# A change to a kernel

A Trainium2 kernel in raw Bass. Each change is traced through the code before it is run; then its result is given, and at the end why.

## The inputs

From the reference program:

~~~python
kernel_name = 'mk_decoder_preln_d1_seqx_r4_f9e012'
~~~

The reference program's inputs, by name, type and shape:

~~~text
x: float32 [1, 2048, 256]
ctx_1024: float32 [1, 1601, 256]
mask_BxSxS2_bf1: bool [1, 2048, 1601]
L0_attn_Wq: float32 [256, 256]
L0_attn_bq: float32 [256]
L0_attn_Wv: float32 [256, 256]
L0_attn_bv: float32 [256]
L0_attn_anomaly_matrix: float32 [256, 256]
L0_xattn_Wq: float32 [256, 256]
L0_xattn_Wkv: float32 [256, 512]
L0_xattn_Wo: float32 [256, 256]
L0_ffn_W1: float32 [4, 256, 1024]
L0_ffn_b1: float32 [4, 1024]
L0_ffn_W2: float32 [4, 1024, 256]
L0_ffn_b2: float32 [4, 256]
L0_ffn_Wg: float32 [256, 4]
L0_ffn_bg: float32 [4]
~~~

## The kernel

This version passes the check below. Parts that the changes do not touch are left out, as marked.

~~~python
from contextlib import ExitStack
import numpy as np
import concourse.bass as bass
from concourse import mybir
ALU = mybir.AluOpType
ACT = mybir.ActivationFunctionType
AX = mybir.AxisListType
F32 = mybir.dt.float32
F32R = mybir.dt.float32r
F16 = mybir.dt.float16
BF16 = mybir.dt.bfloat16
U8 = mybir.dt.uint8
I32 = mybir.dt.int32
U32 = mybir.dt.uint32
P = 128
N = 2048
D = 256
C = D // P
T = N // P
M = 1601
H = 4
HD = D // H
KB = 402
MP = 4 * KB
MC = -(-M // P)
MLAST = M - (MC - 1) * P
NB = N // 512
E = 4
DF = 1024
FC = DF // P
EPS = 1e-5
PAD_BIAS = -3.38e38
MAX_CAP = 3.0e38
MASKED = 3.4e38
REGION = N + P
SPARE = E * REGION
REC = D + 4
BLOCKS = T + E - 1
XROWS = SPARE + E * P
V_TOP = 4096.0
XHALF = 2 * 512
RING = 4
NOBODY = 65536.0
NG = -(-MC // 4)
XG = [range(4 * g, min(4 * g + 4, MC)) for g in range(NG)]
BANKS = {("x", 2, 2): 0, ("x", 2, 3): 1, ("xn",): 2, ("x", 3, 0): 0, ("xq",): 2, ("qs",): 2,
# ... lines 47 to 50 left out
def stage_of(use):
    if use[0] in ("s", "sum"):
        return 0
    if use[0] in ("xn", "xq", "qs") or (use[0] == "x" and (use[1] < 2 or use[1:] in ((2, 0), (2, 1)))):
        return 1
    return 2
def build(nc, io):
    with ExitStack() as ctx:
        emit(nc, io, ctx)
def emit(nc, io, ctx):
    def sb(name, shape, dt, on=None):
        return (on or ctx).enter_context(nc.sbuf_tensor(name, shape, dt))
    def sem(name):
        return ctx.enter_context(nc.semaphore(name))
    u_dram = nc.dram_tensor("u_dram", [T, P, 2 * C, P], F32, kind="Internal").ap()
    rows_dram = nc.dram_tensor("rows_dram", [XROWS, REC], F32, kind="Internal").ap()
    scores = ctx.enter_context(nc.psum_tensor("scores", [P, 4, 512], F32))
    flip = ctx.enter_context(nc.psum_tensor("flip", [P, 3, 512], F32))
    self_out = flip[:, 2, :]
    cross_out = ctx.enter_context(nc.psum_tensor("cross_out", [P, 512], F32))
    ident = sb("ident", [P, P], F32)
# ... lines 72 to 101 left out
    w_stage = sb("w_stage", [P, 2, C * DF], F32, ffn)
# ... lines 103 to 116 left out
    keep = ctx.enter_context(ExitStack())
# ... lines 118 to 129 left out
    v_tmp = sb("v_tmp", [P, 2, D], F32, pro)
    stats_pro = sb("stats_pro", [P, T, 6], F32, pro)
    mv_pro = sb("mv_pro", [P, T, 2], F32, pro)
    var_eps = sb("var_eps", [P, T], F32, pro)
    rstd_pro = sb("rstd_pro", [P, T], F32, pro)
    std_pro = sb("std_pro", [P, T], F32, pro)
    norm_eps = sb("norm_eps", [P, T], F32, pro)
    norm_inv = sb("norm_inv", [P, T], F32, pro)
    row_scale = sb("row_scale", [P, T], F32, pro)
    bq_col = sb("bq_col", [P, C], F32, pro)
    bv_row = sb("bv_row", [P, D], F32, pro)
    pro.close()
    keys_cross = sb("keys_cross", [P, 2, H, MP], F32R, keep)
    vals_cross = sb("vals_cross", [P, MC, H, 2, HD], F16, keep)
    pro2 = ExitStack()
    w2_raw = sb("w2_raw", [P, 4, C, D], F32, pro2)
    wk_dup = sb("wk_dup", [P, 2, C, H, 2, HD], F32R, pro2)
    wv_cross = sb("wv_cross", [P, 2, C, D], F32R, pro2)
    ctx_raw = sb("ctx_raw", [P, C, KB], F32, pro2)
    ctx_t = sb("ctx_t", [P, 2, C, MP], F32R, pro2)
    v_f32 = sb("v_f32", [P, MC, D], F32, pro2)
    v_max = sb("v_max", [P, 2, 4], F32, pro2)
    v_top = sb("v_top", [P, 2], F32, pro2)
    pro2.close()
    loop = ExitStack()
    u_tile = sb("u_tile", [P, 2 * C, P], F32R, loop)
    x_tile = sb("x_tile", [P, D], F32, loop)
    exp_self = sb("exp_self", [P, N], F32, loop)
    ps_self = sb("ps_self", [P, 4, 2, 512], F32R, loop)
    mask_tile = sb("mask_tile", [P, M], U8, loop)
    mask_bias = sb("mask_bias", [P, MP], BF16, loop)
    exp_cross = sb("exp_cross", [P, 2, MP], F32, loop)
    ps_cross = sb("ps_cross", [P, 4, 2, 512], F16, loop)
    x1 = sb("x1", [P, D], F32, loop)
    x1_old = sb("x1_old", [P, D], F32, loop)
    xn = sb("xn", [P, D], F32, loop)
    xt = sb("xt", [P, 2, C, P], F32R, loop)
    qs = sb("qs", [P, H, 2, HD], F32R, loop)
    qt = sb("qt", [P, H, P], F32R, loop)
    o_tile = sb("o_tile", [P, H, HD], F32, loop)
    ot = sb("ot", [P, 2, C, P], F32R, loop)
    xn3 = sb("xn3", [P, D], F32, loop)
    x3t = sb("x3t", [P, C, P], F32, loop)
    bs1 = sb("bs1", [P, 6], F32, loop)
    mv1 = sb("mv1", [P, 2], F32, loop)
    rs1 = sb("rs1", [P, 2], F32, loop)
    bs3 = sb("bs3", [P, 6], F32, loop)
    mv3 = sb("mv3", [P, 2], F32, loop)
    rs3 = sb("rs3", [P, 2], F32, loop)
    norm_col = sb("norm_col", [P, 1], F32, loop)
    smax = sb("smax", [P, NB], F32, loop)
# ... lines 181 to 226 left out
    cross_k_hi = sem("cross_k_hi")
    cross_k_lo = sem("cross_k_lo")
# ... lines 229 to 247 left out
    self_p_lo = sem("self_p_lo")
    self_p_used = sem("self_p_used")
    norm_ready = sem("norm_ready")
    coef_step = sem("coef_step")
    x1_ready = sem("x1_ready")
    stats1 = sem("stats1")
    rstd1 = sem("rstd1")
    xn_ready = sem("xn_ready")
    xn_flipped = sem("xn_flipped")
    xt_hi = sem("xt_hi")
    xt_lo = sem("xt_lo")
    q_ready = sem("q_ready")
    qs_hi = sem("qs_hi")
    qs_lo = sem("qs_lo")
    q_flipped = sem("q_flipped")
    qt_ready = sem("qt_ready")
    bias_ready = sem("bias_ready")
    cross_scores_ready = sem("cross_scores_ready")
    cross_max_half = sem("cross_max_half")
    cross_max_ready = sem("cross_max_ready")
    cross_exp_ready = sem("cross_exp_ready")
    cross_flipped = sem("cross_flipped")
    cross_p_hi = sem("cross_p_hi")
    cross_p_lo = sem("cross_p_lo")
    cross_p_used = sem("cross_p_used")
    o_summed = sem("o_summed")
    o_step = sem("o_step")
    o_ready = sem("o_ready")
# ... lines 276 to 279 left out
    x2_ready = sem("x2_ready")
# ... lines 281 to 310 left out
    w_loaded = [sem("w_loaded_even"), sem("w_loaded_odd")]
# ... lines 312 to 333 left out
    f_stored = sem("f_stored")
    def bank(use):
        return BANKS[use]
    GROUPS = N // 512
    def value_chunks(n):
        return range(MC * n // (2 * H), MC * (n + 1) // (2 * H))
    block = ctx.enter_context(nc.Block())
    CONSTANTS = 15
    MIDDLE = 5
    def run_pipeline(eng, body):
        for j in (0, 1, 2):
            body(j, j)
        with eng.Fori(3, T - 1) as j:
            body(j, MIDDLE)
        for j in (T - 1, T, T + 1):
            body(j, j)
    def run_blocks(eng, body):
        for b in range(RING + 1):
            body(b, b)
        with eng.Fori(RING + 1, BLOCKS - 1 - RING, RING) as b:
            for n in range(RING):
                body(b + n, RING + 1 + n)
        for b in (BLOCKS - 2, BLOCKS - 1, BLOCKS):
            body(b, b)
    @block.sync
    def _(sp):
# ... lines 360 to 363 left out
        for g in range(1, 4):
            sp.dma_start(x_all[:, 4 * g:4 * g + 4, :], x_rows[:, 4 * g:4 * g + 4, :]).then_inc(x_rows_loaded[g], 16)
        sp.dma_start(bq_col[:, :], io["bq"].rearrange("(c p) -> p c", p=P), allow_slow_non_contiguous=True).then_inc(biases_loaded, 16)
        sp.dma_start(bv_row[:, :], bass.AP(io["bv"].tensor, 0, [[0, P], [1, D]])).then_inc(biases_loaded, 16)
        sp.dma_start(bg_row[:, :], bass.AP(io["bg"].tensor, 0, [[0, P], [1, E]])).then_inc(biases_loaded, 16)
# ... lines 369 to 374 left out
        def store_u(g):
            sp.wait_ge(u_lo_ready, C * (g + 1))
            sp.wait_ge(u_hi_ready, C * (g + 1))
            sp.dma_start(u_dram[4 * g:4 * g + 4].rearrange("t p c s -> p t c s"), u_out[:, :, :, :].bitcast(F32)).then_inc(u_stored, 16)
# ... lines 379 to 389 left out
        def loads_a(t):
            sp.dma_start(u_tile[:, :, :].bitcast(F32), u_dram[bass.ds(t, 1), :, :, :].rearrange("a p c s -> p (a c) s")).then_inc(u_loaded, 16)
        def loads_x(t):
            sp.dma_start(x_tile[:, :], io["x"][bass.ds(t * P, P), :]).then_inc(x_loaded, 16)
        def loads_m(t):
            sp.dma_start(mask_tile[:, :], io["mask"][bass.ds(t * P, P), :]).then_inc(mask_loaded, 16)
# ... lines 396 to 399 left out
        def body(j, k):
            if 1 <= k <= T - 1:
                sp.wait_ge(bias_ready, j)
                loads_m(j)
            if k < T - 1:
                sp.wait_ge(scores_ready, 4 * j + 4)
                loads_a(j + 1)
                sp.wait_ge(x1_ready, j + 1)
                loads_x(j + 1)
# ... lines 409 to 428 left out
        def load_rows(b, k):
            if k >= 1:
                sp.wait_ge(rows_loaded, 16 * b)
            row = sp.value_load(table[0:1, 0, bass.ds(b, 1)], min_val=0, max_val=XROWS - P)
            sp.dma_start(rows[:, k % RING, :], rows_dram[bass.ds(row, P), :]).then_inc(rows_loaded, 16)
        for b in range(2):
            load_rows(b, b)
        def blocks(b, k):
            if k < BLOCKS - 2:
                if k >= 2:
                    sp.wait_ge(f_base, b - 1)
                    sp.wait_ge(f_who, b - 1)
                load_rows(b + 2, k + 2)
# ... lines 442 to 444 left out
    def _(pool):
        pool.memset(ident[:, :], 0.0).then_inc(constants_set, 1)
        pool.memset(below[:, :], 1.0).then_inc(constants_set, 1)
        pool.memset(ones[:, :], 1.0).then_inc(constants_set, 1)
        pool.memset(minus_half[:, :], -0.5).then_inc(constants_set, 1)
        pool.memset(plus_half[:, :], 0.5).then_inc(constants_set, 1)
        pool.iota(token[:, :], pattern=[[0, 1]], base=0, channel_multiplier=1,
                  allow_small_or_imprecise_dtypes=True).then_inc(constants_set, 1)
        pool.iota(expert_w[:, :], pattern=[[-1, E]], base=E, channel_multiplier=0,
                  allow_small_or_imprecise_dtypes=True).then_inc(constants_set, 1)
# ... lines 455 to 464 left out
        pool.iota(block_no[:, 1, :], pattern=[[P, BLOCKS]], base=0, channel_multiplier=0,
                  allow_small_or_imprecise_dtypes=True).then_inc(constants_set, 1)
        pool.wait_ge(constants_set, 2)
        pool.affine_select(out=ident[:, :], in_=ident[:, :], compare_op=ALU.not_equal, fill=1.0, base=0,
# ... lines 469 to 473 left out
        for g in range(4):
            cols = slice(4 * g, 4 * g + 4)
            pool.wait_ge(pro_var_ready, g + 1)
            pool.tensor_tensor(rstd_pro[:, cols], var_eps[:, cols], minus_half[:, cols], ALU.pow).then_inc(pro_powers, 1)
            pool.tensor_tensor(std_pro[:, cols], mv_pro[:, cols, 1], plus_half[:, cols], ALU.pow).then_inc(pro_powers, 1)
        pool.wait_ge(v_max_part, 4)
        pool.partition_all_reduce(v_max[:, 1, :], v_max[:, 0, :], P, bass.bass_isa.ReduceOp.max).then_inc(v_pool_step, 1)
        pool.wait_ge(prologue_done, 3)
        pool.memset(mask_bias[:, M:MP], PAD_BIAS).then_inc(padding_set, 1)
        pool.memset(pads[:, :], 0.0).then_inc(padding_set, 1)
        pool.wait_ge(padding_set, 2)
# ... lines 485 to 536 left out
        def blocks(b, k):
            def norm(b, k):
                pool.wait_ge(f_eps, b + 1)
                pool.tensor_tensor(rs_f[:, 1:2], rs_f[:, 0:1], minus_half[:, 0:1], ALU.pow).then_inc(f_rstd, 1)
                if k >= RING:
                    pool.wait_ge(f_stored, 16 * (b - RING + 1))
                pool.wait_ge(rows_loaded, 16 * (b + 1))
                pool.tensor_copy(who[:, k % RING, :], rows[:, k % RING, D:D + 1]).wait_op(constants_set, CONSTANTS, "sem-ge").then_inc(f_who, 1)
# ... lines 545 to 549 left out
            if k >= 1:
# ... lines 551 to 554 left out
                pool.indirect_dma_start(out=io["out"][:, :],
                                        out_offset=bass.IndirectOffsetOnAxis(ap=who[:, (k - 1) % RING, 0:1], axis=0),
                                        in_=out_f[:, (k - 1) % 2, :], in_offset=None, bounds_check=last_row,
                                        oob_is_err=False).wait_op(constants_set, CONSTANTS, "sem-ge").then_inc(f_stored, 16)
        run_blocks(pool, blocks)
    @block.tensor
    def _(pe):
        def three(out, lhs, rhs, first=True, last=True):
            n = 0
            for c in range(C):
                for a, b in ((0, 0), (0, 1), (1, 0)):
                    mm = pe.matmul(out, lhs(a, c), rhs(b, c), start=(n == 0 and first), stop=(n == 3 * C - 1 and last))
                    n += 1
            return mm
        def self_u(g):
            for o in range(C):
                if g == 0:
                    pe.wait_ge(self_w_lo, 3)
                pe.wait_ge(pro_q_lo, C * (g + 1))
                if g:
                    pe.wait_ge(u_lo_ready, C * (g - 1) + o + 1)
                out = self_out if o == 0 else cross_out
                three(out[:, :], lambda a, c: w_self[:, 2, a, c, o * P:(o + 1) * P],
                      lambda b, c: keys_self[:, b, c, g * 512:(g + 1) * 512]).then_inc(pro_u_ready, 1)
        pe.wait_ge(constants_set, CONSTANTS)
        def flip_x_pro(g):
            for c in range(C):
                pe.wait_ge(rows_scaled, 4 * (g + 1))
                if g:
                    pe.wait_ge(pro_xt_lo, C * (g - 1) + c + 1)
                for n in range(4):
                    tr = pe.transpose(flip[:, c, n * P:(n + 1) * P], x_all[:, 4 * g + n, c * P:(c + 1) * P], ident[:, :])
                tr.then_inc(pro_flipped, 1)
        flip_x_pro(0)
        for g in range(GROUPS):
# ... lines 590 to 607 left out
        for m in range(MC):
            rows = P if m < MC - 1 else MLAST
            if m == 0:
                pe.wait_ge(cross_w_lo, 2)
            pe.wait_ge(ctx_lo, (m * P + rows - 1) // KB + 1)
            if m >= 2:
                pe.wait_ge(cross_v_copied, m - 1)
            three(flip[0:rows, m % 2, 0:D], lambda a, c: ctx_t[:, a, c, m * P:m * P + rows],
                  lambda b, c: wv_cross[:, b, c, :]).then_inc(cross_v_ready, 1)
        for g in range(4):
            for h in range(H):
                if g:
                    pe.wait_ge(cross_k_lo, H * (g - 1) + h + 1)
                elif h < 2:
                    pe.wait_ge(pro_q_lo, C * GROUPS)
                else:
                    pe.wait_ge(pro_v_biased, 4 * GROUPS)
                three(scores[:, h, 0:KB], lambda a, c: wk_dup[:, a, c, h, :, :],
                      lambda b, c: ctx_t[:, b, c, g * KB:(g + 1) * KB]).then_inc(cross_k_ready, 1)
        pe.wait_ge(cross_k_lo, 4 * H)
        def self_scores(j, k, n):
            if n == 0:
                pe.wait_ge(u_loaded, 16 * (j + 1))
            if k >= 2:
                pe.wait_ge(cross_max_half if n < 2 else cross_max_ready, 4 * (j - 1))
            elif k == 1:
                pe.wait_ge(self_exp, 1 + n // 2)
            three(scores[:, n, :], lambda a, c: u_tile[:, a * C + c, :],
                  lambda b, c: keys_self[:, b, c, n * 512:(n + 1) * 512]).then_inc(scores_ready, 1)
        def self_flip(j, k, g):
            use = ("s", g)
            if g % 2 == 0:
                pe.wait_ge(self_exp, 2 * j + g // 2 + 1)
            for n in range(4):
                m = 4 * g + n
                tr = pe.transpose(flip[:, bank(use), n * P:(n + 1) * P], exp_self[:, m * P:(m + 1) * P], ident[:, :])
            tr.then_inc(self_flipped, 1)
        def self_values(j, k, g):
            pe.wait_ge(self_p_lo, 4 * j + g + 1)
            for n in range(4):
                m = 4 * g + n
                for a, b in ((0, 0), (0, 1), (1, 0)):
                    mm = pe.matmul(self_out[:, 0:D], ps_self[:, g, a, n * P:(n + 1) * P], vals_self[:, m, b, :],
                                   start=(m == 0 and a == 0 and b == 0), stop=(m == T - 1 and a == 1))
            mm.then_inc(self_p_used, 1)
        def cross_scores(j, k, h, half):
            if h == 0 and half == 0:
                pe.wait_ge(qt_ready, j)
            if h == 0 and k < T:
                pe.wait_ge(self_exp, 2 * j + half + 1)
            if h > 0 or k >= T:
                pe.wait_ge(cross_max_ready if half else cross_max_half, 4 * (j - 1) + h)
            for n in (2 * half, 2 * half + 1):
                for part in range(2):
                    mm = pe.matmul(scores[:, n, 0:KB], qt[:, h, :], keys_cross[:, part, h, n * KB:(n + 1) * KB],
                                   start=(part == 0), stop=(part == 1))
            mm.then_inc(cross_scores_ready, 1)
        def cross_flip(j, k, h, g):
            use = ("x", h, g)
            t = j - stage_of(use)
            if g % 2 == 0:
                pe.wait_ge(cross_exp_ready, 8 * t + 2 * h + g // 2 + 1)
            for n, m in enumerate(XG[g]):
                rows = P if m < MC - 1 else MLAST
                tr = pe.transpose(flip[0:rows, bank(use), n * P:(n + 1) * P], exp_cross[:, h % 2, m * P:m * P + rows], ident[:, :])
            tr.then_inc(cross_flipped, 1)
        def cross_values(j, k, h, g):
            t = j - (2 if (h, g) in ((2, 0), (2, 1)) else stage_of(("x", h, g)))
            pe.wait_ge(cross_p_lo, 16 * t + 4 * h + g + 1)
            if h == 0 and g == 0 and k >= 2:
                pe.wait_ge(o_summed, t)
            for n, m in enumerate(XG[g]):
                rows = P if m < MC - 1 else MLAST
                pe.matmul(cross_out[:, h * P:(h + 1) * P], ps_cross[0:rows, g, 0, n * P:(n + 1) * P],
                          vals_cross[0:rows, m, h, :, :], start=(m == 0), stop=False, skip_group_check=True)
                mm = pe.matmul(cross_out[:, h * P:h * P + HD], ps_cross[0:rows, g, 1, n * P:(n + 1) * P],
                               vals_cross[0:rows, m, h, 0, :], start=False, stop=(m == MC - 1), skip_group_check=True)
            mm.then_inc(cross_p_used, 1)
        def small(use, j, k, ready, value, filled, work):
            pe.wait_ge(ready, value)
            work(flip[:, bank(use), :]).then_inc(filled, 1)
        def flip_row(src):
            def work(out):
                for c in range(C):
                    tr = pe.transpose(out[:, c * P:(c + 1) * P], src[:, c * P:(c + 1) * P], ident[:, :])
                return tr
            return work
        def flip_queries(out):
            for h in range(H):
                tr = pe.transpose(out[:, h * P:(h + 1) * P], qs[:, h, :, :].bitcast(F32), ident[:, :])
            return tr
        def gate(out):
            for c in range(C):
                mm = pe.matmul(out[:, 0:E], x3t[:, c, :], wg[:, c, :], start=(c == 0), stop=(c == C - 1))
            return mm
        def rank(out):
            pe.matmul(out[:, 0:E], below[:, :], onehot16[:, :], start=True, stop=True)
            return pe.matmul(out[:, E:2 * E], ones[:, :], onehot16[:, :], start=True, stop=True)
        def body(j, k):
            a, b, c = k < T, 1 <= k <= T, k >= 2
            if a:
                self_scores(j, k, 0)
# ... lines 710 to 728 left out
            if c:
                pe.wait_ge(cross_p_lo, 16 * j - 21)
                cross_flip(j, k, 3, 0)
            if b:
                pe.wait_ge(xt_lo, j)
                small(("xq",), j, k, xt_lo, j, q_ready,
                      lambda out: three(out[:, 0:D], lambda a, c: xt[:, a, c, :], lambda b, c: wq_cross[:, b, c, :]))
            if a:
                self_scores(j, k, 3)
            if c:
                cross_values(j, k, 2, 0)
            if b:
                pe.wait_ge(qs_lo, j)
                small(("qs",), j, k, qs_lo, j, q_flipped, flip_queries)
            if c:
                cross_values(j, k, 2, 1)
                cross_values(j, k, 2, 2)
                cross_values(j, k, 2, 3)
                pe.wait_ge(cross_p_lo, 16 * j - 20)
                cross_flip(j, k, 3, 1)
                if k == T + 1:
                    pe.wait_ge(cross_p_lo, 16 * j - 22)
                else:
                    pe.wait_ge(qt_ready, j)
                cross_flip(j, k, 3, 2)
                cross_values(j, k, 3, 0)
            if b:
                cross_scores(j, k, 0, 0)
            if a:
                if k == 1:
                    pe.wait_ge(self_p_lo, 4 * j)
                elif k > 0:
                    pe.wait_ge(cross_p_lo, 16 * j - 19)
                self_flip(j, k, 0)
            if c:
                cross_values(j, k, 3, 1)
                pe.wait_ge(cross_p_lo, 16 * j - 18)
                cross_flip(j, k, 3, 3)
            if a:
                if k == 1:
                    pe.wait_ge(qt_ready, j)
                elif k > 0:
                    pe.wait_ge(cross_p_lo, 16 * j - 17)
                self_flip(j, k, 1)
            if b:
                cross_scores(j, k, 0, 1)
            if c:
                cross_values(j, k, 3, 2)
            if a:
                pe.wait_ge(self_p_lo, 4 * j + 1)
                self_flip(j, k, 2)
            if b:
                cross_scores(j, k, 1, 0)
# ... lines 782 to 866 left out
        def flip_x(b, k):
            pe.wait_ge(f_xn, b + 1)
            for c in range(C):
                tr = pe.transpose(self_out[:, c * P:(c + 1) * P], xn_f[:, c * P:(c + 1) * P], ident[:, :])
            tr.then_inc(f_x_flipped, 1)
        def blocks(b, k):
            if k == 0:
                flip_x(0, 0)
            if k >= 1:
                for n in range(2):
                    pe.wait_ge(f_gelu, 2 * (b - 1) + n + 1)
                    for c in range(4):
                        f = 4 * n + c
                        tr = pe.transpose(flip[:, n, c * P:(c + 1) * P], hidden[:, f * P:(f + 1) * P], ident[:, :])
                    tr.then_inc(f_h_flipped, 1)
            if k < BLOCKS:
                if k == 0:
# ... lines 884 to 891 left out
            if k >= 1:
# ... lines 893 to 897 left out
                for f in range(FC):
                    if f % 4 == 0:
                        pe.wait_ge(f_ht_lo, 2 * (b - 1) + f // 4 + 1)
                    for a, p in ((0, 0), (0, 1), (1, 0)):
                        mm = pe.matmul(cross_out[:, 0:D], ht[:, a, f, :], w2s[:, p, f, bass.ds(off2, D)],
                                       start=(f == 0 and a == 0 and p == 0), stop=(f == FC - 1 and a == 1))
                mm.then_inc(f_y, 1)
        run_blocks(pe, blocks)
    @block.scalar
    def _(act):
        def copy(out, in_, **kw):
            return act.activation(out, in_, ACT.Copy, **kw)
        act.wait_ge(self_w_loaded, 16 * 3)
        for n in range(3):
            copy(w_self[:, n, 0, :, :], w_raw[:, n, :, :]).then_inc(self_w_hi, 1)
        def u_hi(g):
            for o in range(C):
                act.wait_ge(pro_u_ready, C * g + o + 1)
                if g:
                    act.wait_ge(u_stored, 16 * g)
                out = self_out if o == 0 else cross_out
                act.activation(u_out[:, :, o, :], out[:, :].rearrange("p (t s) -> p t s", t=4), ACT.Copy,
                               scale=1.0 / 16.0).then_inc(u_hi_ready, 1)
        def xt_hi_pro(g):
            for c in range(C):
                act.wait_ge(pro_flipped, C * g + c + 1)
                if g >= 2:
                    act.wait_ge(pro_v_ready, 4 * (g - 1))
                    act.wait_ge(pro_q_ready, C * (g - 1))
                copy(xt_pro[:, g % 2, 0, c, :], flip[:, c, :]).then_inc(pro_xt_hi, 1)
        xt_hi_pro(0)
        act.wait_ge(biases_loaded, 64)
        for g in range(GROUPS):
# ... lines 931 to 936 left out
            for n in range(4):
                act.wait_ge(pro_v_biased, 4 * g + n + 1)
                copy(vals_self[:, 4 * g + n, 0, :], v_tmp[:, n % 2, :]).then_inc(pro_v_hi, 1)
            u_hi(g)
            if g == 0:
                act.wait_ge(cross_w_loaded, 64)
                for dup in range(2):
                    copy(wk_dup[:, 0, :, :, dup, :], w2_raw[:, 0, :, :].rearrange("p c (h d) -> p c h d", h=H)).then_inc(cross_w_hi, 1)
                for n, w in ((1, wv_cross), (2, wq_cross), (3, wo_cross)):
                    copy(w[:, 0, :, :], w2_raw[:, n, :, :]).then_inc(cross_w_hi, 1)
            act.wait_ge(ctx_loaded, 16 * (g + 1))
            act.wait_ge(v_scale_step, 1)
            copy(ctx_t[:, 0, :, g * KB:min((g + 1) * KB, M)], ctx_raw[:, :, 0:min(KB, M - g * KB)]).then_inc(ctx_hi, 1)
        for m in range(MC):
            rows = P if m < MC - 1 else MLAST
            act.wait_ge(cross_v_ready, m + 1)
            act.wait_ge(v_pool_step, 1)
            copy(v_f32[0:rows, m, :], flip[0:rows, m % 2, 0:D]).then_inc(cross_v_copied, 1)
        act.wait_ge(u_stored, 16 * GROUPS)
        act.wait_ge(u_lo_ready, C * GROUPS)
        act.wait_ge(pro_v_lo, 4 * GROUPS)
        for g in range(4):
            for h in range(H):
                act.wait_ge(cross_k_ready, H * g + h + 1)
                copy(keys_cross[:, 0, h, g * KB:(g + 1) * KB], scores[:, h, 0:KB]).then_inc(cross_k_hi, 1)
                if g >= 2:
                    for m in value_chunks(H * (g - 2) + h):
                        act.wait_ge(v_scale_step, 4)
                        act.activation(vals_cross[:, m, :, 0, :], v_f32[:, m, :].rearrange("p (h d) -> p h d", h=H), ACT.Copy,
                                       scale=v_scale[:, 0:1]).then_inc(cross_v_hi, 1)
        copy(barrier[:, 0:1], ident[:, 0:1]).then_inc(prologue_done, 1)
        act.wait_ge(prologue_done, 3)
        def weights_hi(n):
            e = n % E
            act.wait_ge(w_loaded[n % 2], 16 * (n // 2 + 1))
            if n < E:
                copy(w1s[:, 0, :, e * DF:(e + 1) * DF], w_stage[:, n % 2, :].rearrange("p (c n) -> p c n", c=C)).then_inc(w_hi, 1)
            else:
                act.wait_ge(cross_p_used, 16 * T)
                copy(w2s[:, 0, :, e * D:(e + 1) * D], w_stage[:, n % 2, :].rearrange("p (c n) -> p c n", c=FC)).then_inc(w_hi, 1)
        def cross_hi(j, k, h, g):
            use = ("x", h, g)
            t = j - stage_of(use)
            act.wait_ge(cross_flipped, 16 * t + 4 * h + g + 1)
            if h + g + k > 3 + 0:
                pass
            w = len(XG[g]) * P
            rows = P if g < NG - 1 else MLAST
            if not (k == 1 and h == 0):
                act.wait_ge(cross_p_used, 16 * t + 4 * h + g - 3)
            copy(ps_cross[0:rows, g, 0, 0:w], flip[0:rows, bank(use), 0:w]).then_inc(cross_p_hi, 1)
        def self_hi(j, k, g):
            act.wait_ge(self_flipped, 4 * j + g + 1)
            if k >= 1:
                act.wait_ge(self_p_used, 4 * j + g - 3)
            copy(ps_self[:, g, 0, :], flip[:, bank(("s", g)), :]).then_inc(self_p_hi, 1)
        def body(j, k):
            a, b, c = k < T, 1 <= k <= T, k >= 2
            if k == T + 1:
                act.activation(barrier[:, 1:2], ident[:, 0:1], ACT.Gelu).then_inc(gelu_table, 1)
            if c:
                cross_hi(j, k, 2, 2)
            if b:
                act.wait_ge(xn_flipped, j)
                copy(xt[:, 0, :, :], flip[:, bank(("xn",)), 0:D].rearrange("p (c s) -> p c s", c=C)).then_inc(xt_hi, 1)
            if c:
                cross_hi(j, k, 2, 3)
            if k == T:
                weights_hi(0)
            if b:
                act.wait_ge(q_ready, j)
                if k >= 2:
                    act.wait_ge(q_flipped, j - 1)
                copy(qs[:, :, 0, :], flip[:, bank(("xq",)), 0:D].rearrange("p (h d) -> p h d", h=H)).then_inc(qs_hi, 1)
            if c:
                cross_hi(j, k, 3, 0)
            if b:
                act.wait_ge(q_flipped, j)
                if k >= 2:
                    act.wait_ge(cross_scores_ready, 8 * (j - 1))
                act.activation(qt[:, :, :], flip[:, bank(("qs",)), :].rearrange("p (h s) -> p h s", h=H), ACT.Copy,
                               scale=HD ** -0.5).then_inc(qt_ready, 1)
            if a:
                self_exps(j, k, 0)
            if c:
                cross_hi(j, k, 3, 1)
                cross_hi(j, k, 3, 2)
            if a:
                self_exps(j, k, 1)
                self_hi(j, k, 0)
            if c:
                cross_hi(j, k, 3, 3)
            if k == T:
                weights_hi(1)
# ... lines 1031 to 1039 left out
            if c:
                act.wait_ge(o_flipped, j - 1)
                copy(ot[:, 0, :, :], flip[:, bank(("o",)), 0:D].rearrange("p (c s) -> p c s", c=C)).then_inc(ot_hi, 1)
            if k == T + 1:
                weights_hi(5)
# ... lines 1045 to 1057 left out
            if c:
                act.wait_ge(x3_flipped, j - 1)
                if k > 2:
                    act.wait_ge(gate_ready, j - 2)
                copy(x3t[:, :, :], flip[:, bank(("x3",)), 0:D].rearrange("p (c s) -> p c s", c=C)).then_inc(x3t_ready, 1)
            if b:
                cross_hi(j, k, 1, 2)
# ... lines 1065 to 1068 left out
            if b:
# ... lines 1070 to 1073 left out
                cross_exp(j, k, 3, 1)
        def self_exps(j, k, half):
            if half == 0:
                act.wait_ge(self_max, j + 1)
                if k >= 1:
                    act.wait_ge(self_p_used, 4 * j)
                    act.wait_ge(x1_ready, j)
            banks = slice(half * NB // 2, (half + 1) * NB // 2)
            act.activation(exp_self[:, half * N // 2:(half + 1) * N // 2].rearrange("p (n s) -> p n s", n=NB // 2),
                           scores[:, banks, :], ACT.Exp, bias=sneg[:, 0:1],
                           accum_out=sden[:, half:half + 1]).then_inc(self_exp, 1)
        def cross_exp(j, k, h, half):
            if half == 0:
                act.wait_ge(cross_max_ready, 4 * (j - 1) + h + 1)
                if h == 0 and k >= 2:
                    act.wait_ge(o_step, 3 * (j - 1))
            cols = slice(XHALF, MP) if half else slice(0, XHALF)
            act.activation(exp_cross[:, h % 2, cols], exp_cross[:, h % 2, cols], ACT.Exp, bias=xneg[:, h % 2, 1:2],
                           scale=-1.0, accum_out=xden[:, half, h:h + 1]).then_inc(cross_exp_ready, 1)
        run_pipeline(act, body)
        copy(barrier[:, 0:1], ident[:, 0:1]).then_inc(attention_done, 1)
        for n in (E + 2, E + 3):
            weights_hi(n)
        act.wait_ge(attention_done, 3)
        def blocks(b, k):
            def x_hi_f(b):
                act.wait_ge(f_x_flipped, b + 1)
                copy(xt_f[:, 0, :, :], self_out[:, 0:D].rearrange("p (c s) -> p c s", c=C)).then_inc(f_xt_hi, 1)
            def gelu(b, n):
                act.wait_ge(f_bias, 2 * b + n + 1)
                cols = slice(n * 512, (n + 1) * 512)
                act.activation(hidden[:, cols], hidden[:, cols], ACT.Gelu).then_inc(f_gelu, 1)
            if k == 0:
                x_hi_f(0)
            if k >= 1:
                for n in range(2):
                    act.wait_ge(f_h_flipped, 2 * (b - 1) + n + 1)
                    if k >= 2:
                        act.wait_ge(f_y, b - 1)
                    copy(ht[:, 0, 4 * n:4 * n + 4, :], flip[:, n, :].rearrange("p (c s) -> p c s", c=4)).then_inc(f_ht_hi, 1)
            if k < BLOCKS:
                gelu(b, 0)
# ... lines 1116 to 1121 left out
    def _(dve):
        def low(out, full, hi):
            return dve.tensor_tensor(out, full, hi, ALU.subtract)
        def statistics_pro(g):
            tiles = range(4 * g, 4 * g + 4)
            dve.wait_ge(x_rows_loaded[g], 16)
            for t in tiles:
                dve.bn_stats(stats_pro[:, t, :], x_all[:, t, :]).then_inc(pro_stats, 1)
            dve.wait_ge(pro_stats, 8 * g + 4)
            for t in tiles:
                dve.bn_aggr(mv_pro[:, t, :], stats_pro[:, t, :]).then_inc(pro_stats, 1)
            dve.wait_ge(pro_stats, 8 * g + 8)
            dve.tensor_scalar(var_eps[:, 4 * g:4 * g + 4], mv_pro[:, 4 * g:4 * g + 4, 1], EPS, None, ALU.add).then_inc(pro_var_ready, 1)
        def scale_rows(g):
# ... lines 1136 to 1139 left out
            dve.wait_ge(norm_step, 4 * g + 1)
            dve.tensor_scalar(norm_eps[:, cols], norms[:, cols], 1e-9, None, ALU.add).then_inc(norm_step, 1)
            dve.wait_ge(norm_step, 4 * g + 2)
            dve.reciprocal(norm_inv[:, cols], norm_eps[:, cols]).then_inc(norm_step, 1)
            dve.wait_ge(norm_step, 4 * g + 3)
            dve.tensor_tensor(row_scale[:, cols], norm_inv[:, cols], rstd_pro[:, cols], ALU.mult).then_inc(norm_step, 1)
            dve.wait_ge(norm_step, 4 * g + 4)
            for t in range(4 * g, 4 * g + 4):
                dve.tensor_scalar(x_all[:, t, :], x_all[:, t, :], mv_pro[:, t, 0:1], row_scale[:, t:t + 1],
                                  ALU.subtract, ALU.mult).then_inc(rows_scaled, 1)
        def xt_lo_pro(g):
            for c in range(C):
                dve.wait_ge(pro_xt_hi, C * g + c + 1)
                low(xt_pro[:, g % 2, 1, c, :], flip[:, c, :], xt_pro[:, g % 2, 0, c, :].bitcast(F32)).then_inc(pro_xt_lo, 1)
        def u_lo(g):
            for o in range(C):
                dve.wait_ge(u_hi_ready, C * g + o + 1)
                out = self_out if o == 0 else cross_out
                dve.scalar_tensor_tensor(out=u_out[:, :, C + o, :], in0=out[:, :].rearrange("p (t s) -> p t s", t=4),
                                         scalar=1.0 / 16.0, in1=u_out[:, :, o, :].bitcast(F32), op0=ALU.mult,
                                         op1=ALU.subtract).then_inc(u_lo_ready, 1)
        dve.memset(ctx_t[:, :, :, M:MP].bitcast(F32), 0.0).then_inc(v_scale_step, 1)
        statistics_pro(0)
        for n in range(3):
            if n == 1:
                scale_rows(0)
            dve.wait_ge(self_w_hi, n + 1)
            low(w_self[:, n, 1, :, :], w_raw[:, n, :, :], w_self[:, n, 0, :, :].bitcast(F32)).then_inc(self_w_lo, 1)
            if n == 1:
                xt_lo_pro(0)
# ... lines 1170 to 1172 left out
        for g in range(GROUPS):
# ... lines 1174 to 1207 left out
            if g == 1:
                for n, w in ((1, wv_cross), (2, wq_cross), (3, wo_cross)):
                    dve.wait_ge(cross_w_hi, 2 + n)
                    low(w[:, 1, :, :], w2_raw[:, n, :, :], w[:, 0, :, :].bitcast(F32)).then_inc(cross_w_lo, 1)
            dve.wait_ge(ctx_hi, g + 1)
            cols = slice(g * KB, min((g + 1) * KB, M))
            low(ctx_t[:, 1, :, cols], ctx_raw[:, :, 0:min(KB, M - g * KB)], ctx_t[:, 0, :, cols].bitcast(F32)).then_inc(ctx_lo, 1)
        dve.wait_ge(u_stored, 16 * GROUPS)
        for g in range(4):
            for h in range(H):
                if g == 0:
                    dve.wait_ge(cross_v_copied, MC)
                    dve.tensor_reduce(v_max[:, 0, h:h + 1], v_f32[:, MC * h // H:MC * (h + 1) // H, :], AX.XY, ALU.max,
                                      apply_absolute_value=True).then_inc(v_max_part, 1)
                dve.wait_ge(cross_k_hi, H * g + h + 1)
                cols = slice(g * KB, (g + 1) * KB)
                low(keys_cross[:, 1, h, cols], scores[:, h, 0:KB], keys_cross[:, 0, h, cols].bitcast(F32)).then_inc(cross_k_lo, 1)
                if g == 1 and h == H - 1:
                    dve.wait_ge(v_pool_step, 2)
                    dve.tensor_reduce(v_top[:, 0:1], v_max[:, 1, :], AX.X, ALU.max).then_inc(v_top_ready, 1)
                    dve.wait_ge(v_top_ready, 1)
                    dve.tensor_scalar(v_top[:, 1:2], v_top[:, 0:1], 1e-30, 1.0 / V_TOP, ALU.max, ALU.mult).then_inc(v_scale_step, 1)
                    dve.wait_ge(v_scale_step, 2)
                    dve.tensor_copy(v_scale[:, 1:2], v_top[:, 1:2]).then_inc(v_scale_step, 1)
                    dve.reciprocal(v_scale[:, 0:1], v_top[:, 1:2]).then_inc(v_scale_step, 1)
                if g >= 2:
                    for m in value_chunks(H * (g - 2) + h):
                        dve.wait_ge(cross_v_hi, m + 1)
                        dve.wait_ge(v_scale_step, 4)
# ... lines 1237 to 1239 left out
        dve.wait_ge(cross_v_lo, MC)
        dve.wait_ge(cross_k_lo, 4 * H)
        dve.tensor_copy(barrier[:, 1:2], ident[:, 0:1]).then_inc(prologue_done, 2)
        dve.wait_ge(prologue_done, 3)
        def weights_lo(n, part=None):
            e = n % E
            dve.wait_ge(w_hi, n + 1)
            if n < E:
                w, cols, ch = w1s, slice(e * DF, (e + 1) * DF), C
            else:
                w, cols, ch = w2s, slice(e * D, (e + 1) * D), FC
            at = slice(0, ch) if part is None else slice(part * ch // 2, (part + 1) * ch // 2)
            op = low(w[:, 1, at, cols], w_stage[:, n % 2, :].rearrange("p (c n) -> p c n", c=ch)[:, at, :],
                     w[:, 0, at, cols].bitcast(F32))
            if part != 0:
                op.then_inc(w_lo, 1)
        def cross_lo(j, k, h, g):
            use = ("x", h, g)
            t = j - stage_of(use)
            w = len(XG[g]) * P
            rows = P if g < NG - 1 else MLAST
            dve.wait_ge(cross_p_hi, 16 * t + 4 * h + g + 1)
            low(ps_cross[0:rows, g, 1, 0:w], flip[0:rows, bank(use), 0:w], ps_cross[0:rows, g, 0, 0:w]).then_inc(cross_p_lo, 1)
        def self_lo(j, k, g):
            dve.wait_ge(self_p_hi, 4 * j + g + 1)
            low(ps_self[:, g, 1, :], flip[:, bank(("s", g)), :], ps_self[:, g, 0, :].bitcast(F32)).then_inc(self_p_lo, 1)
        def part_max(j, k, n):
            dve.wait_ge(scores_ready, 4 * j + n + 1)
            dve.tensor_reduce(smax[:, n:n + 1], scores[:, n, :], AX.X, ALU.max).then_inc(max_part, 1)
        def cross_max(j, k, h, half):
            dve.wait_ge(cross_scores_ready, 8 * (j - 1) + 2 * h + half + 1)
            if half == 0:
                if h == 0:
                    dve.wait_ge(bias_ready, j)
                if h >= 2 or k >= 2:
                    dve.wait_ge(cross_flipped, 16 * (j - 1) + 4 * (h - 1))
            else:
                dve.wait_ge(cross_max_half, 4 * (j - 1) + h + 1)
            cols = slice(2 * half * KB, 2 * (half + 1) * KB)
            dve.tensor_tensor_reduce(exp_cross[:, h % 2, cols].rearrange("p (n s) -> p n s", n=2),
                                     scores[:, 2 * half:2 * half + 2, 0:KB],
                                     mask_bias[:, cols].rearrange("p (n s) -> p n s", n=2), -1.0,
                                     xneg[:, h % 2, 0:1] if half else MAX_CAP, ALU.add, ALU.min,
                                     xneg[:, h % 2, half:half + 1]).wait_op(constants_set, CONSTANTS, "sem-ge").then_inc(cross_max_ready if half else cross_max_half, 1)
        def body(j, k):
            a, b, c = k < T, 1 <= k <= T, k >= 2
# ... lines 1286 to 1291 left out
            if b:
                dve.wait_ge(xt_hi, j)
                low(xt[:, 1, :, :], flip[:, bank(("xn",)), 0:D].rearrange("p (c s) -> p c s", c=C),
                    xt[:, 0, :, :].bitcast(F32)).then_inc(xt_lo, 1)
            if a:
                part_max(j, k, 1)
                part_max(j, k, 2)
            if c:
                cross_lo(j, k, 2, 3)
            if k == T:
                weights_lo(0)
            if b:
                dve.wait_ge(qs_hi, j)
                low(qs[:, :, 1, :], flip[:, bank(("xq",)), 0:D].rearrange("p (h d) -> p h d", h=H),
                    qs[:, :, 0, :].bitcast(F32)).then_inc(qs_lo, 1)
            if a:
                part_max(j, k, 3)
                dve.wait_ge(max_part, 4 * j + 4)
                dve.tensor_reduce(sneg[:, 0:1], smax[:, :], AX.X, ALU.max, negate=True).then_inc(self_max, 1)
            if c:
                dve.wait_ge(cross_exp_ready, 8 * (j - 1))
                dve.tensor_tensor(xcoef[:, 2, :], xden[:, 0, :], xden[:, 1, :], ALU.add).then_inc(o_step, 1)
                dve.wait_ge(o_step, 3 * (j - 1) - 2)
                dve.reciprocal(xcoef[:, 0, :], xcoef[:, 2, :]).then_inc(o_step, 1)
                dve.wait_ge(o_step, 3 * (j - 1) - 1)
                dve.tensor_scalar(xcoef[:, 1, :], xcoef[:, 0, :], v_scale[:, 1:2], None, ALU.mult).then_inc(o_step, 1)
                cross_lo(j, k, 3, 0)
# ... lines 1319 to 1334 left out
            if c:
# ... lines 1336 to 1340 left out
                dve.tensor_tensor(o_tile[:, :, :], o_tile[:, :, :],
                                  xcoef[:, 1, :].unsqueeze(2).broadcast_to([P, H, HD]), ALU.mult).then_inc(o_ready, 1)
            if b:
                cross_max(j, k, 1, 0)
# ... lines 1345 to 1362 left out
            if c:
                dve.wait_ge(wo_ready, j - 1)
                dve.wait_ge(record_filled, j - 1)
                dve.tensor_tensor(record[:, 0:D], flip[:, bank(("wo",)), 0:D], record[:, 0:D], ALU.add).then_inc(x2_ready, 1)
                dve.wait_ge(x2_ready, j - 1)
                dve.bn_stats(bs3[:, :], record[:, 0:D]).then_inc(stats3, 1)
# ... lines 1369 to 1437 left out
        def pad_rows():
            dve.wait_ge(rank_used, T - 1)
            for n in range(2):
                dve.tensor_scalar(pad_f[:, n, :], seen[:, :], lane[:, 0:1], float(n * P), ALU.add, ALU.add).then_inc(pad_dest, 1)
            dve.wait_ge(pad_dest, 2)
            dve.tensor_copy(pad_i[:, :, :], pad_f[:, :, :]).then_inc(pad_dest_i, 1)
        def gates(j, k, part):
            def after(n):
                dve.wait_ge(gate_step, 6 * (j - 2) + n)
            if part == 0:
                dve.wait_ge(gate_ready, j - 1)
                dve.tensor_tensor(logits[:, :], flip[:, bank(("gate",)), 0:E], bg_row[:, :], ALU.add).then_inc(logits_ready, 1)
                dve.wait_ge(logits_ready, j - 1)
                dve.tensor_reduce(gsc[:, 0, 0:1], logits[:, :], AX.X, ALU.max).then_inc(gate_step, 1)
# ... lines 1452 to 1468 left out
        def ranks(j, k):
            dve.wait_ge(rank_ready, j - 1)
            dve.tensor_tensor(rank_e[:, :], flip[:, bank(("rank",)), 0:E], seen[:, :], ALU.add).then_inc(rank_added, 1)
            dve.wait_ge(rank_added, j - 1)
            dve.tensor_tensor(seen[:, :], flip[:, bank(("rank",)), E:2 * E], seen[:, :], ALU.add).then_inc(rank_used, 1)
        def destination(j, k):
            dve.tensor_tensor_reduce(gsc[:, 5, :], rank_e[:, :], onehot[:, :], 1.0, 0.0, ALU.mult, ALU.add,
                                     dest[:, 0:1]).then_inc(dest_step, 1)
            dve.wait_ge(dest_step, j - 1)
            if k > 2:
                dve.wait_ge(routed, 16 * (j - 2))
            dve.tensor_copy(dest_i[:, :], dest[:, :]).then_inc(dest_ready, 1)
        run_pipeline(dve, body)
        dve.tensor_copy(barrier[:, 2:3], ident[:, 0:1]).then_inc(attention_done, 2)
        steps = [0]
        def step(op):
            steps[0] += 1
            op.then_inc(table_step, 1)
            dve.wait_ge(table_step, steps[0])
# ... lines 1488 to 1524 left out
        def normalise(b, k):
            dve.wait_ge(f_rstd, b + 1)
            if k >= 1:
                dve.wait_ge(f_x_flipped, b)
            dve.tensor_scalar(xn_f[:, :], rows[:, k % RING, 0:D], mv_f[:, 0:1], rs_f[:, 1:2], ALU.subtract,
                              ALU.mult).then_inc(f_xn, 1)
        def blocks(b, k):
            def x_lo_f(b):
                dve.wait_ge(f_xt_hi, b + 1)
                low(xt_f[:, 1, :, :], self_out[:, 0:D].rearrange("p (c s) -> p c s", c=C),
                    xt_f[:, 0, :, :].bitcast(F32)).then_inc(f_xt_lo, 1)
# ... lines 1536 to 1574 left out
def kernel(**inputs):
# ... lines 1576 to 1579 left out
    def array(name):
        return _np.asarray(inputs[name])
# ... lines 1582 to 1602 left out
    for name, a in laid_out.items():
        arrays[name] = _np.ascontiguousarray(a)
        io[name] = nc.dram_tensor(name, arrays[name].shape, _mybir.dt.from_np(arrays[name].dtype), kind="ExternalInput").ap()
    io["out"] = nc.dram_tensor("out", (N, D), F32, kind="ExternalOutput").ap()
# ... lines 1607 to 1610 left out
~~~

## The check

Each version is built for the chip and then run in the instruction-level simulator with its race detector on. The run must end, and the outputs must be finite and agree with the reference within bounds. A version can fail by a data race, a semaphore race, a deadlock, NaN or inf, wrong values, a read of memory that it has not written, or a refusal by the build. The simulator fills memory that was never written with NaN and refuses most reads of bytes that still belong to an earlier tile.

## Change 1, to the kernel above

~~~diff
--- before.py
+++ after.py
@@ -139,9 +139,10 @@
     bq_col = sb("bq_col", [P, C], F32, pro)
     bv_row = sb("bv_row", [P, D], F32, pro)
     pro.close()
-    keys_cross = sb("keys_cross", [P, 2, H, MP], F32R, keep)
+    keys_cross = sb("keys_cross", [P, H, MP], F32R, keep)
     vals_cross = sb("vals_cross", [P, MC, H, 2, HD], F16, keep)
     pro2 = ExitStack()
+    clear_of_self = sb("clear_of_self", [P, H * MP], F32, pro2)
     w2_raw = sb("w2_raw", [P, 4, C, D], F32, pro2)
     wk_dup = sb("wk_dup", [P, 2, C, H, 2, HD], F32R, pro2)
     wv_cross = sb("wv_cross", [P, 2, C, D], F32R, pro2)
@@ -164,8 +165,8 @@
     x1_old = sb("x1_old", [P, D], F32, loop)
     xn = sb("xn", [P, D], F32, loop)
     xt = sb("xt", [P, 2, C, P], F32R, loop)
-    qs = sb("qs", [P, H, 2, HD], F32R, loop)
-    qt = sb("qt", [P, H, P], F32R, loop)
+    q_pair = sb("q_pair", [P, H, 2, HD], F32, loop)
+    qt = sb("qt", [P, 2, H, P], F32R, loop)
     o_tile = sb("o_tile", [P, H, HD], F32, loop)
     ot = sb("ot", [P, 2, C, P], F32R, loop)
     xn3 = sb("xn3", [P, D], F32, loop)
@@ -257,10 +258,10 @@
     xt_hi = sem("xt_hi")
     xt_lo = sem("xt_lo")
     q_ready = sem("q_ready")
-    qs_hi = sem("qs_hi")
-    qs_lo = sem("qs_lo")
+    q_copied = sem("q_copied")
     q_flipped = sem("q_flipped")
-    qt_ready = sem("qt_ready")
+    qt_hi = sem("qt_hi")
+    qt_lo = sem("qt_lo")
     bias_ready = sem("bias_ready")
     cross_scores_ready = sem("cross_scores_ready")
     cross_max_half = sem("cross_max_half")
@@ -652,16 +653,18 @@
             mm.then_inc(self_p_used, 1)
         def cross_scores(j, k, h, half):
             if h == 0 and half == 0:
-                pe.wait_ge(qt_ready, j)
+                pe.wait_ge(qt_lo, j)
             if h == 0 and k < T:
                 pe.wait_ge(self_exp, 2 * j + half + 1)
             if h > 0 or k >= T:
                 pe.wait_ge(cross_max_ready if half else cross_max_half, 4 * (j - 1) + h)
-            for n in (2 * half, 2 * half + 1):
-                for part in range(2):
-                    mm = pe.matmul(scores[:, n, 0:KB], qt[:, h, :], keys_cross[:, part, h, n * KB:(n + 1) * KB],
-                                   start=(part == 0), stop=(part == 1))
-            mm.then_inc(cross_scores_ready, 1)
+            pair = (2 * half, 2 * half + 1)
+            for n in pair:
+                pe.matmul(scores[:, n, 0:KB], qt[:, 0, h, :], keys_cross[:, h, n * KB:(n + 1) * KB], start=True, stop=False)
+            for n in pair:
+                half_rows = slice(HD * (n % 2), HD * (n % 2) + HD)
+                pe.matmul(scores[:, n, 0:KB], qt[half_rows, 1, h, :], keys_cross[half_rows, h, n * KB:(n + 1) * KB],
+                          start=False, stop=True).then_inc(cross_scores_ready, 1)
         def cross_flip(j, k, h, g):
             use = ("x", h, g)
             t = j - stage_of(use)
@@ -694,7 +697,7 @@
             return work
         def flip_queries(out):
             for h in range(H):
-                tr = pe.transpose(out[:, h * P:(h + 1) * P], qs[:, h, :, :].bitcast(F32), ident[:, :])
+                tr = pe.transpose(out[:, h * P:(h + 1) * P], q_pair[:, h, :, :], ident[:, :])
             return tr
         def gate(out):
             for c in range(C):
@@ -738,8 +741,7 @@
             if c:
                 cross_values(j, k, 2, 0)
             if b:
-                pe.wait_ge(qs_lo, j)
-                small(("qs",), j, k, qs_lo, j, q_flipped, flip_queries)
+                small(("qs",), j, k, q_copied, j, q_flipped, flip_queries)
             if c:
                 cross_values(j, k, 2, 1)
                 cross_values(j, k, 2, 2)
@@ -749,7 +751,7 @@
                 if k == T + 1:
                     pe.wait_ge(cross_p_lo, 16 * j - 22)
                 else:
-                    pe.wait_ge(qt_ready, j)
+                    pe.wait_ge(qt_lo, j)
                 cross_flip(j, k, 3, 2)
                 cross_values(j, k, 3, 0)
             if b:
@@ -766,7 +768,7 @@
                 cross_flip(j, k, 3, 3)
             if a:
                 if k == 1:
-                    pe.wait_ge(qt_ready, j)
+                    pe.wait_ge(qt_lo, j)
                 elif k > 0:
                     pe.wait_ge(cross_p_lo, 16 * j - 17)
                 self_flip(j, k, 1)
@@ -958,7 +960,7 @@
         for g in range(4):
             for h in range(H):
                 act.wait_ge(cross_k_ready, H * g + h + 1)
-                copy(keys_cross[:, 0, h, g * KB:(g + 1) * KB], scores[:, h, 0:KB]).then_inc(cross_k_hi, 1)
+                copy(keys_cross[:, h, g * KB:(g + 1) * KB], scores[:, h, 0:KB]).then_inc(cross_k_hi, 1)
                 if g >= 2:
                     for m in value_chunks(H * (g - 2) + h):
                         act.wait_ge(v_scale_step, 4)
@@ -1007,15 +1009,15 @@
                 act.wait_ge(q_ready, j)
                 if k >= 2:
                     act.wait_ge(q_flipped, j - 1)
-                copy(qs[:, :, 0, :], flip[:, bank(("xq",)), 0:D].rearrange("p (h d) -> p h d", h=H)).then_inc(qs_hi, 1)
+                act.activation(q_pair[:, :, :, :], flip[:, bank(("xq",)), 0:D].rearrange("p (h d) -> p h d", h=H)
+                               .unsqueeze(2).broadcast_to([P, H, 2, HD]), ACT.Copy, scale=HD ** -0.5).then_inc(q_copied, 1)
             if c:
                 cross_hi(j, k, 3, 0)
             if b:
                 act.wait_ge(q_flipped, j)
                 if k >= 2:
-                    act.wait_ge(cross_scores_ready, 8 * (j - 1))
-                act.activation(qt[:, :, :], flip[:, bank(("qs",)), :].rearrange("p (h s) -> p h s", h=H), ACT.Copy,
-                               scale=HD ** -0.5).then_inc(qt_ready, 1)
+                    act.wait_ge(cross_scores_ready, 16 * (j - 1))
+                copy(qt[:, 0, :, :], flip[:, bank(("qs",)), :].rearrange("p (h s) -> p h s", h=H)).then_inc(qt_hi, 1)
             if a:
                 self_exps(j, k, 0)
             if c:
@@ -1221,7 +1223,9 @@
                                       apply_absolute_value=True).then_inc(v_max_part, 1)
                 dve.wait_ge(cross_k_hi, H * g + h + 1)
                 cols = slice(g * KB, (g + 1) * KB)
-                low(keys_cross[:, 1, h, cols], scores[:, h, 0:KB], keys_cross[:, 0, h, cols].bitcast(F32)).then_inc(cross_k_lo, 1)
+                low_rows = slice(0, HD) if g % 2 else slice(HD, P)
+                low(keys_cross[low_rows, h, cols], scores[low_rows, h, 0:KB],
+                    keys_cross[low_rows, h, cols].bitcast(F32)).then_inc(cross_k_lo, 1)
                 if g == 1 and h == H - 1:
                     dve.wait_ge(v_pool_step, 2)
                     dve.tensor_reduce(v_top[:, 0:1], v_max[:, 1, :], AX.X, ALU.max).then_inc(v_top_ready, 1)
@@ -1267,7 +1271,7 @@
             dve.wait_ge(scores_ready, 4 * j + n + 1)
             dve.tensor_reduce(smax[:, n:n + 1], scores[:, n, :], AX.X, ALU.max).then_inc(max_part, 1)
         def cross_max(j, k, h, half):
-            dve.wait_ge(cross_scores_ready, 8 * (j - 1) + 2 * h + half + 1)
+            dve.wait_ge(cross_scores_ready, 16 * (j - 1) + 4 * h + 2 * half + 2)
             if half == 0:
                 if h == 0:
                     dve.wait_ge(bias_ready, j)
@@ -1301,9 +1305,9 @@
             if k == T:
                 weights_lo(0)
             if b:
-                dve.wait_ge(qs_hi, j)
-                low(qs[:, :, 1, :], flip[:, bank(("xq",)), 0:D].rearrange("p (h d) -> p h d", h=H),
-                    qs[:, :, 0, :].bitcast(F32)).then_inc(qs_lo, 1)
+                dve.wait_ge(qt_hi, j)
+                low(qt[:, 1, :, :], flip[:, bank(("qs",)), :].rearrange("p (h s) -> p h s", h=H),
+                    qt[:, 0, :, :].bitcast(F32)).then_inc(qt_lo, 1)
             if a:
                 part_max(j, k, 3)
                 dve.wait_ge(max_part, 4 * j + 4)
~~~

### Trace

1. The hunks in order.
 - `keys_cross` shrinks from [P, 2, H, MP] to [P, H, MP]. `clear_of_self` [P, H * MP] F32 is added first in `pro2`.
 - `qs` becomes `q_pair` (F32), and `qt` gains a leading 2.
 - `qs_hi`, `qs_lo`, `qt_ready` become `q_copied`, `qt_hi`, `qt_lo`.
 - `cross_scores` uses one 128-row and one 64-row matmul per bank, with two increments per call.
 - `flip_queries` reads `q_pair`. Four PE waits move to `q_copied` or `qt_lo`.
 - ACT writes the high keys over all rows, makes the scaled broadcast copy, and writes `qt[:, 0]`.
 - DVE lowers half the key rows in place, rescales the `cross_max` wait, and writes `qt[:, 1]`.

2. Is the product still complete? `wk_dup` puts the head's keys on rows 0–63 and again on 64–127. With `low_rows = slice(0, HD) if g % 2 else slice(HD, P)`, g=0 leaves high keys on 0–63 and low keys on 64–127; g=1 is the reverse. The first matmul gives qh·kh + qh·kl. The second, for n=0, takes rows 0–63 (kh); for n=1, rows 64–127 (kh); n=2 and n=3 repeat this. It adds ql·kh, so only ql·kl is dropped. The scale moved into the `q_pair` copy. The values agree.

3. Is the in-place low write ordered? `dve.wait_ge(cross_k_hi, H * g + h + 1)` follows ACT's write of all rows, and `in1` has exactly the output's pattern. PE reads keys only after `pe.wait_ge(cross_k_lo, 4 * H)`. One input is PSUM and one SBUF, which VectorE may take. Closed.

4. Can two row tiles meet in one bank? The 64-row matmuls go to banks 2·half and 2·half+1, different banks. The 128-row matmuls occupy all rows. The Trainium skill (PSUM page) warns about different row tiles in one bank; these use separate banks. `start=True` clears only its own bank, so the accumulating matmul adds to its own partial sum. Closed.

5. Semaphore counts: 4 heads × 2 halves × 2 = 16 per tile. `cross_max` waits 16(j-1)+4h+2half+2: at j=1, h=0, half=0 this is 2; h=3, half=1 gives 16. ACT at j=2 waits 16, and later 16(j-1). PE matmuls complete in order by the TensorE page, so the count covers the earlier 128-row reads as well. The counts fit.

6. Does anything wait in a circle? In body j ACT does `q_copied`, `cross_hi(3,0)`, then waits `q_flipped`. PE issues `cross_flip(3,0)` before xq, then `cross_values(2,0)`, then the query flip. With t=j-2, `cross_hi(3,0)` needs `cross_p_used` 16t+9, which is `cross_values(2,0)`. DVE reaches the `qt_hi` wait after `cross_lo(2,3)`, and nothing ACT needs for `qt_hi` comes later on DVE. At k=1 the c parts are absent; at k=T `weights_lo(0)` needs only ACT's earlier `weights_hi(0)`. No cycle in the printed lines.

7. Is bank 2 safe while DVE reads the flipped queries? `xq` and `qs` both use bank 2. PE overwrites xq after `q_copied`, and now DVE no longer reads xq. The former `qt_ready` waits before `cross_flip(3,2)` and the k=1 `self_flip(1)` are now `qt_lo`, covering DVE's read. `q_pair` is reused after `q_flipped` j-1. Closed.

8. Operand legality: the ACT input [P, H, 2, HD] has three free dimensions, with a zero step on a read; the ISA layout is 4-D. `qt` and keys are F32R, written by ACT or DVE outputs. Closed.

9. What do the addresses do? Bytes per partition: one key half is 4·1608·4 = 25728; `vals_cross` is 13·4·2·64·2 = 13312. Before, the two together took 51456+13312 = 64768; now 39040. `clear_of_self` puts 25728 back, so `w2_raw` and the rest of `pro2` do not move. However, it closes with `pro2`, so `loop` now starts 25728 bytes lower.

10. Does anything else share those bytes? `w_stage` lives on `ffn`, 16384 bytes. Its slices imply `w1s` = 2·2·4096·4 = 65536 and `w2s` = 2·8·1024·4 = 65536. These with `keep` and `loop` cannot all stand side by side, so `ffn` must overlay them. The declarations and `ffn.close()` are left out. The printed waits still fit one placement: `w1s` is written from k=T, when `keys_self` and `vals_self` (32768 each by their indexing) are dead; `w2s` waits `cross_p_used` 16*T, as needed over `keys_cross` and `vals_cross`; `w_stage` follows at 65536 past the start of `keys_cross`.

11. Under that placement, where did `w_stage` fall before? At `loop` offsets 768 to 17152: `u_tile` (0–2048), `x_tile` (to 3072), `exp_self` (to 11264), and the head of `ps_self` (to 27648). All are self-attention buffers, dead once k=T. This explains why staging may begin at k=T.

12. Where does it fall now? 65536-39040 = 26496, so offsets 26496 to 42880: the tail of `ps_self`, `mask_tile` (1601 bytes), `mask_bias` (3216), then most of `exp_cross` (12864, to about 45350). `w2s` reaches 26496, only self buffers, and it waits for 16*T, so it is harmless.

13. Are those buffers live then? In body T, `weights_hi(0)` reads `w_stage` before `cross_hi(3,0)`. `cross_max` still writes `exp_cross` for tile T-1, using `mask_bias`, and PE still runs `cross_flip(3,1)`, `(3,2)`, `(3,3)` from `exp_cross[:, 1]`. `weights_hi(1)` comes in the same body and `weights_hi(5)` at T+1. The loads must land before these reads. ACT and DVE staging reads stand beside `exp_cross` writes, and the printed `cross_max` waits (`cross_scores_ready`, `bias_ready`, `cross_flipped`, `cross_max_half`, `constants_set`) name no staging semaphore. The SP wait before the loads is left out, but a load early enough for `weights_hi(0)` cannot wait for the end of cross attention without a deadlock.

14. Do the early loads of `loop` tiles meet prologue buffers? Those SP waits are left out; nothing is concluded.

15. Weighing: arithmetic, counts, banks and wait order all hold. The weak point is the shifted `loop` region, where weight staging would overlap the live `mask_bias` and `exp_cross` in the final bodies. The placement is inferred from sizes and waits rather than read, but the fit is close. The forecast is a data race between weight staging and cross-attention buffers.

Verdict before the run: it fails with a data race (chance of passing: 22 in 100).

### Result

The version failed with a data race.

~~~text
RaceCondition: Single-core race (core 0)
WRITE(w_stage) without proper synchronization with prior op READ(exp_cross) which is PE instruction #4829, but this WRITE is only synchronized with PE instructions through #4828. The current op is SDMA packets on HWDGE queue of SP (qSPDynamicHW) engines 0,1,2,3,4,5,6,7,8,9,10,11,12,13,14,15 (#71 on engine 0).
Prior Instruction I-2749 :  PE Matmult wait:S[x2_ready]>=14 out=[dt.float32@flip_set+512:[[1536, 128], [1, 128]]] in=[dt.float32@ident_set:[[128, 128], [1, 128]], dt.float32@exp_cross_set+512:[[3216, 128], [1, 128]]] start_tensor_calc=True stop_tensor_calc=True is_transpose=True tile_size=(128, 128) tile_position=(0, 0) 
Current Instruction I-144 :  SP DMACopy wait:S[x1_ready]>=16 out=[dt.float32@w_stage_set:[[4096, 128], [1024, 2], [1, 1024]]] in=[dt.float32@W1_set:[[1024, 128], [131072, 2], [1, 1024]]] queue=qSPDynamicHW mode=Copy oob_is_err=True cce_op=AluOpType.bypass single_packet=False ant_dge_precooked=True  update:S[w_loaded_even]+=16
~~~

## Trying a fix

Steps 9, 12 and 13 found this. SP's I-144 (x1_ready>=16) writes w_stage over PE's I-2749, a transpose of exp_cross+512, covered only through #4828 of #4829. clear_of_self must outlive pro2; q_pair fills 2048 of its bytes, offsetting qt's growth.

~~~diff
--- before.py
+++ after.py
@@ -142,6 +142,7 @@
     keys_cross = sb("keys_cross", [P, H, MP], F32R, keep)
     vals_cross = sb("vals_cross", [P, MC, H, 2, HD], F16, keep)
+    clear_of_stage = sb("clear_of_stage", [P, H * MP - 2 * H * HD], F32, keep)
     pro2 = ExitStack()
-    clear_of_self = sb("clear_of_self", [P, H * MP], F32, pro2)
+    clear_of_self = sb("clear_of_self", [P, 2 * H * HD], F32, pro2)
     w2_raw = sb("w2_raw", [P, 4, C, D], F32, pro2)
     wk_dup = sb("wk_dup", [P, 2, C, H, 2, HD], F32R, pro2)
@@ -154,4 +155,5 @@
     pro2.close()
     loop = ExitStack()
+    q_pair = sb("q_pair", [P, H, 2, HD], F32, loop)
     u_tile = sb("u_tile", [P, 2 * C, P], F32R, loop)
     x_tile = sb("x_tile", [P, D], F32, loop)
@@ -166,5 +168,4 @@
     xn = sb("xn", [P, D], F32, loop)
     xt = sb("xt", [P, 2, C, P], F32R, loop)
-    q_pair = sb("q_pair", [P, H, 2, HD], F32, loop)
     qt = sb("qt", [P, 2, H, P], F32R, loop)
     o_tile = sb("o_tile", [P, H, HD], F32, loop)
~~~

The kept pad of 23680 bytes plus q_pair's 2048 makes 25728, so u_tile through xt return to their old addresses. The doubled qt fills the old qs and qt slots, so later tiles and the space total also match the passing kernel. The pro2 tiles stay put. The new risk is q_pair, likely under w2s, but ACT waits for cross_p_used 16 * T, after its last transpose. A fault hidden later in the run remains possible, though unlikely. Chance of passing: 88 in 100.

The patched version passed the check.

The pass confirms that the restored layout clears the reported overlap; the patched version was not run on a chip. The patch cures the fault by separating addresses and adds no wait. It gives up reuse of 23680 bytes, held unused by `clear_of_stage`. Padding `keep` by the full 25728 would also restore the base, but `loop` would end 2048 bytes later. Moving `q_pair` was not tested alone, and its overlap with `w2s` rests on left-out lines.

## Why change 1 failed

The rule comes from the race message: a write to shared bytes must be ordered after an earlier read. The SP wait follows self-attention, likely its last tile, and does not order all of cross-attention's reads: the message covers PE only through #4828.

In the passing kernel that wait was enough because the first slot likely covered `loop` offsets 768 to 8960: `u_tile`, `x_tile` and part of `exp_self`.

The bytes are really shared, so a chip could flip weights instead of probabilities (not run).

The trace in hindsight. The verdict was right. Step 9 decided it, seeing that `clear_of_self` "closes with `pro2`"; steps 10 and 12 then computed offset 26496, and step 13 reached live `exp_cross`.

Steps 10 to 13 rested on left-out placement and SP waits, guessed from sizes. The message confirms the `w_stage`/`exp_cross` overlap and supplies the wait. Step 13 examined body T and `exp_cross[:, 1]`; the message's read is in `exp_cross[:, 0]`, and its `x2_ready` wait likely places it in body T-1.

The `mask_bias` overlap in step 12 follows from the same shift; restoring the start of `u_tile` removes it from the patched version too. The patched version's pass found no fault from step 14's early loads, though the SP waits remain left out.

To carry over. When a change resizes a long-lived buffer, recompute the base of every later scope, counting a pad only while its own scope is open. Where tiles there now share bytes with another region, such as weight staging, check that the waits chosen for the old overlap also order the new one.
